# A change to a kernel

A Trainium2 kernel in raw Bass. Each change is traced through the code before it is run; then its result is given, and at the end why.

## The inputs

From the reference program:

~~~python
kernel_name = 'mk_recurrent_d1_jaxref_r4_25e84b'
~~~

The reference program's inputs, by name, type and shape:

~~~text
L0_attn_hidden_states: float32 [4, 512, 1024]
L0_attn_in_proj_w: float32 [10304, 1024]
L0_attn_conv_weight: float32 [6144, 4]
L0_attn_conv_bias: float32 [6144]
L0_attn_dt_bias: float32 [64]
L0_attn_A_log: float32 [64]
L0_attn_D: float32 [64]
L0_attn_norm_weight: float32 [4096]
L0_attn_out_proj_w: float32 [1024, 4096]
L0_ffn_W_res: float32 [16, 1024]
L0_ffn_W_pre: float32 [4, 1024]
L0_ffn_W_post: float32 [4, 1024]
L0_ffn_H_res_base: float32 [4, 4]
L0_ffn_H_pre_base: float32 [4]
L0_ffn_H_post_base: float32 [4]
L0_ffn_gate: float32 [1]
L0_ffn_W_branch: float32 [256, 256]
~~~

## The kernel

This version passes the check below. Parts that the changes do not touch are left out, as marked.

~~~python
from contextlib import ExitStack
import concourse.bass as bass
from concourse import mybir
F32 = mybir.dt.float32
F32R = mybir.dt.float32r
ALU = mybir.AluOpType
ACT = mybir.ActivationFunctionType
AX = mybir.AxisListType
P = 128
TOKENS, DM = 2048, 1024
SEQ = 512
HALF = 1024
HALVES = TOKENS // HALF
SEQS = HALF // SEQ
NT = HALF // P
CHUNKS = SEQ // P
KT = DM // P
HEADS, HD, GROUPS = 64, 64, 8
HPG = HEADS // GROUPS
GC = HPG * HD
XT = GC // P
INNER = HEADS * HD
CONV_TILES = XT + 2
TILES = CONV_TILES + XT
SLOTS = TILES * SEQS
CONV_SLOTS = CONV_TILES * SEQS
GATE_SLOTS = XT * SEQS
OT = INNER // P
STREAMS, CW = 4, 256
# ... lines 30 to 34 left out
def need(eng, sem, value):
    if isinstance(value, int) and value <= 0:
        return
    eng.wait_ge(sem, value)
def chunk_tile(k):
    return CHUNKS * (k % SEQS) + k // SEQS
class Core:
    def __init__(self, nc, ctx, dram):
        self.nc, self.dram = nc, dram
        self.phase_sems = []
        def sb(name, shape, dt=F32):
            return ctx.enter_context(nc.sbuf_tensor(name, shape, dt))
        self.bank = [ctx.enter_context(nc.psum_tensor(f"bank{i}", [P, 512], F32)) for i in range(8)]
# ... lines 48 to 63 left out
def setup_block(nc, core, mix):
    d = core.dram
    with ExitStack() as ctx:
# ... lines 67 to 72 left out
        def _(sp):
            sp.dma_start(mix.conv_w[:, :, :, :], d["conv_w"]).then_inc(loaded, 16)
            sp.dma_start(mix.norm_w[:, :, :], d["norm_w"]).then_inc(loaded, 16)
            sp.dma_start(mix.d_all[:, :], d["D"].partition_broadcast(P)).then_inc(loaded, 16)
            sp.dma_start(mix.dt_bias[:, :], d["dt_bias"]).then_inc(loaded, 16)
            sp.dma_start(mix.a_neg[:, :], d["A_log"]).then_inc(loaded, 16)
            sp.dma_start(core.gate_value[:, :], d["gate"].partition_broadcast(P)).then_inc(loaded, 16)
# ... lines 80 to 102 left out
class Mixer:
    def __init__(self, nc, ctx):
        def sb(name, shape, dt=F32):
            return ctx.enter_context(nc.sbuf_tensor(name, shape, dt))
# ... lines 107 to 118 left out
def prepare_block(nc, core, mix, half):
    d = core.dram
    bank = core.bank
    with ExitStack() as ctx:
        def sb(name, shape, dt=F32):
            return ctx.enter_context(nc.sbuf_tensor(f"{name}_{half}", shape, dt))
        def sem(name):
            return core.semaphore(f"{name}_{half}")
        base = sb("base", [P, SMALL - HEADS])
        w_branch = sb("w_branch", [P, 2, CW])
# ... lines 129 to 147 left out
        last = sb("last", [P, HEADS, NT])
# ... lines 149 to 152 left out
        mixed = sb("mixed", [P, 2, CW])
        mixed_t = sb("mixed_t", [P, 2, CW])
        branch = sb("branch", [P, NT, CW])
# ... lines 156 to 166 left out
        mix_step, mix_turned, mix_copied = sem("mix_step"), sem("mix_turned"), sem("mix_copied")
        branch_done, branch_copied, branch_stored = sem("branch_done"), sem("branch_copied"), sem("branch_stored")
        block = ctx.enter_context(nc.Block())
        @block.sync
        def _(sp):
            for t in range(NT):
                sp.dma_start(xt[:, t, :], d["x"][half * NT + t]).then_inc(x_loaded[t], 16)
                if t == 1:
                    sp.dma_start(small_raw[:, :, :], d["w_small"]).then_inc(params_loaded, 16)
                    sp.dma_start(base[:, :], d["base"].partition_broadcast(P)).then_inc(params_loaded, 16)
                    sp.dma_start(w_branch[:, :, :], d["w_branch"]).then_inc(params_loaded, 16)
            sp.wait_ge(scanned, NT + 1)
            sp.dma_start(d["last"][half], last_fm[:, :]).then_inc(last_stored, 16)
            sp.dma_start(d["cum"][half].rearrange("t h i -> h t i"),
                         cum_fm[:, :].rearrange("h (t i) -> h t i", i=P)).then_inc(cum_stored, 16)
            sp.wait_ge(last_stored, 16)
            sp.dma_start(last[:, :, :], d["last"][half].partition_broadcast(P)).then_inc(last_loaded, 16)
            sp.wait_ge(branch_copied, NT)
            sp.dma_start(d["branch"][half], branch[:, :, :]).then_inc(branch_stored, 16)
            sp.wait_ge(cum_stored, 16)
            sp.wait_ge(branch_stored, 16)
        @block.gpsimd
        def _(pool):
            for t in range(NT):
                pool.wait_ge(aggr_done, t + 1)
                pool.tensor_scalar(var_eps[:, t:t + 1], mv[:, t, 1:2], LN_EPS, None, ALU.add).then_inc(eps_done, 1)
# ... lines 193 to 196 left out
            pool.tensor_scalar(ms_eps[:, :], xsq[:, :], 1.0 / DM, RMS_EPS, ALU.mult, ALU.add).then_inc(eps_done, 1)
# ... lines 198 to 200 left out
        def _(dve):
            def split_low(n):
                t, h = divmod(n, 2)
                dve.wait_ge(hi_done, n + 1)
                dve.tensor_tensor(mix.x_lo[:, 4 * h:4 * h + 4, t * P:(t + 1) * P],
                                  bank[n % 4][:, :].rearrange("p (k c) -> p k c", c=P),
# ... lines 207 to 230 left out
            dve.tensor_scalar(pos[:, :], small[0:HEADS, :], mix.dt_bias[:, 0:1], 0.0,
                              ALU.add, ALU.max).then_inc(dt_step, 1)
            dve.wait_ge(dt_step, 2)
            dve.wait_ge(soft_step, 3)
            dve.tensor_tensor(dt_fm[:, :], pos[:, :], soft[:, :], ALU.add).then_inc(dt_step, 1)
# ... lines 236 to 239 left out
            for t in range(NT):
                dve.tensor_tensor_scan(cum_fm[:, t * P:(t + 1) * P], ones[:, :],
                                       log_decay[:, t * P:(t + 1) * P], 0.0, ALU.mult, ALU.add).then_inc(scanned, 1)
            dve.wait_ge(scanned, NT)
            dve.tensor_copy(last_fm[:, :], cum_fm[:, P - 1::P]).then_inc(scanned, 1)
            for h in range(2):
                dve.wait_ge(to_tokens, h + 1)
                dve.tensor_copy(logits[:, 4 * h:4 * h + 4, :],
                                bank[2 + h][:, 0:4 * SMALL].rearrange("p (t c) -> p t c", c=SMALL)[:, :, HEADS:]
# ... lines 249 to 254 left out
            dve.tensor_tensor(logits[:, :, :], logits[:, :, :],
                              base[:, :].unsqueeze(1).to_broadcast([P, NT, SMALL - HEADS]), ALU.add).then_inc(lg_step, 1)
# ... lines 257 to 265 left out
            dve.tensor_reduce(sm_sum[:, :, :], sm[:, :, :, :], AX.X, ALU.add).then_inc(lg_step, 1)
# ... lines 267 to 273 left out
            for t in range(NT):
                if t >= 2:
                    dve.wait_ge(mix_turned, t - 1)
                dve.tensor_scalar(mixed[:, t % 2, :], xt[:, t, 0:CW], sm[:, t, 0, 0:1], None, ALU.mult).then_inc(mix_step, 1)
                for s in range(1, STREAMS):
                    dve.wait_ge(mix_step, STREAMS * t + s)
                    dve.scalar_tensor_tensor(mixed[:, t % 2, :], xt[:, t, s * CW:(s + 1) * CW], sm[:, t, 0, s:s + 1],
                                             mixed[:, t % 2, :], ALU.mult, ALU.add).then_inc(mix_step, 1)
            dve.wait_ge(last_loaded, 16)
            dve.wait_ge(tokens_copied, 3)
            dve.tensor_tensor(mix.decay[:, :, :], last[:, :, :].rearrange("p h t -> p t h"), mix.cum[:, :, :],
                              ALU.subtract).then_inc(tables, 1)
        @block.scalar
        def _(act):
            def high(n):
                t, h = divmod(n, 2)
                act.wait_ge(turned, n + 1)
                act.activation(mix.x_hi[:, 4 * h:4 * h + 4, t * P:(t + 1) * P],
                               bank[n % 4][:, :].rearrange("p (k c) -> p k c", c=P), ACT.Copy).then_inc(hi_done, 1)
            for t in range(NT):
                act.wait_ge(xn_done, t + 1)
                act.activation(junk[:, :], xt[:, t, :], ACT.Square, accum_out=xsq[:, t:t + 1]).then_inc(sq_done, 1)
                high(2 * t)
                high(2 * t + 1)
            act.wait_ge(params_loaded, 48)
            act.activation(small_hi[:, :, :], small_raw[:, :, :], ACT.Copy).then_inc(small_step, 1)
            for s in range(SEQS):
                act.wait_ge(small_done, s + 1)
                act.activation(small[:, s * SEQ:(s + 1) * SEQ], bank[4 + s][0:SMALL, :], ACT.Copy).then_inc(small_copied, 1)
            act.wait_ge(small_copied, 2)
            act.activation(soft[:, :], small[0:HEADS, :], ACT.Abs, bias=mix.dt_bias[:, 0:1]).then_inc(soft_step, 1)
            act.wait_ge(soft_step, 1)
            act.activation(soft[:, :], soft[:, :], ACT.Exp, scale=-1.0).then_inc(soft_step, 1)
            act.wait_ge(soft_step, 2)
            act.activation(soft[:, :], soft[:, :], ACT.Ln, bias=1.0).then_inc(soft_step, 1)
            act.wait_ge(to_tokens, 4)
            act.activation(mix.dt[:, :, :], bank[0][:, :].rearrange("p (t h) -> p t h", h=HEADS), ACT.Copy).then_inc(tokens_copied, 1)
            act.activation(mix.cum[:, :, :], bank[1][:, :].rearrange("p (t h) -> p t h", h=HEADS), ACT.Copy).then_inc(tokens_copied, 1)
            act.activation(mix.exp_cum[:, :, :], bank[1][:, :].rearrange("p (t h) -> p t h", h=HEADS), ACT.Exp).then_inc(tokens_copied, 1)
            act.wait_ge(lg_step, 6)
# ... lines 314 to 326 stand in the diff
        def _(pe):
            for n in range(2 * NT):
                t, h = divmod(n, 2)
                pe.wait_ge(xn_done, t + 1)
                need(pe, lo_done, n - 3)
                for k in range(4):
                    mm = pe.transpose(bank[n % 4][:, k * P:(k + 1) * P],
                                      xt[:, t, (4 * h + k) * P:(4 * h + k + 1) * P], core.ident[:, :])
                mm.then_inc(turned, 1)
            pe.wait_ge(lo_done, 2 * NT)
            pe.wait_ge(small_step, 2)
            for s in range(SEQS):
                toks = slice(s * SEQ, (s + 1) * SEQ)
                for k in range(KT):
                    pe.matmul(bank[4 + s][0:SMALL, :], small_hi[:, k, :], mix.x_hi[:, k, toks],
                              start=(k == 0), stop=False)
                    pe.matmul(bank[4 + s][0:SMALL, :], small_hi[:, k, :], mix.x_lo[:, k, toks],
                              start=False, stop=False)
                    mm = pe.matmul(bank[4 + s][0:SMALL, :], small_lo[:, k, :], mix.x_hi[:, k, toks],
                                   start=False, stop=(k == KT - 1))
                mm.then_inc(small_done, 1)
            pe.wait_ge(small_copied, 2)
            for h in range(2):
                for t in range(4 * h, 4 * h + 4):
                    mm = pe.transpose(bank[2 + h][:, (t % 4) * SMALL:(t % 4 + 1) * SMALL],
                                      small[:, t * P:(t + 1) * P], core.ident[0:SMALL, 0:SMALL])
                mm.then_inc(to_tokens, 1)
            pe.wait_ge(dt_step, 3)
            for t in range(NT):
                mm = pe.transpose(bank[0][:, t * HEADS:(t + 1) * HEADS], dt_fm[:, t * P:(t + 1) * P],
                                  core.ident[0:HEADS, 0:HEADS])
            mm.then_inc(to_tokens, 1)
            pe.wait_ge(scanned, NT)
            for t in range(NT):
# ... lines 361 to 373 stand in the diff
                    mm = pe.matmul(bank[6 + t % 2][:, 0:CW], mixed_t[:, t % 2, c * P:(c + 1) * P],
                                   w_branch[:, c, :], start=(c == 0), stop=(c == 1))
                mm.then_inc(branch_done, 1)
START = CONV_SLOTS
MULT = CONV_SLOTS + 1
TURN = SLOTS
def mixer_block(nc, core, mix, half):
    d = core.dram
    bank_proj = core.bank[0:2]
    bank_x, bank_bg, bank_y, bank_inter, bank_state, bank_turn = core.bank[2:8]
    with ExitStack() as ctx:
        def sb(name, shape, dt=F32):
            return ctx.enter_context(nc.sbuf_tensor(f"{name}_{half}", shape, dt))
        def sem(name):
            return core.semaphore(f"{name}_{half}")
        w_raw = sb("w_raw", [P, 2, KT, P])
        w_hi = [sb(f"w_hi{i}", [P, KT, P], F32R) for i in range(2)]
        w_lo = [sb(f"w_lo{i}", [P, KT, P], F32R) for i in range(2)]
        acc = sb("acc", [P, 2, SEQ])
        th = sb("th", [P, 2, SEQ])
# ... lines 394 to 432 left out
        def groups(eng, step):
            step(0, True, False)
            step(1, False, False)
            with eng.Fori(2, GROUPS - 1) as g:
# ... lines 437 to 443 left out
        def _(sp):
            def load_w(g, m):
                n = TILES * g + m
                need(sp, w_split, n - 1)
                sp.dma_start(w_raw[:, m % 2, :, :], d["w_in"][g, m]).then_inc(w_loaded[m % 2], 16)
            def store(g, k):
                sp.wait_ge(gated, NT * g + k + 1)
                t = chunk_tile(k)
                sp.dma_start(d["y"][half, bass.ds(g * XT, XT), :, t * P:(t + 1) * P].rearrange("k p i -> p k i"),
                             yg[:, k % 2, :, :]).then_inc(stored[k % 2], 16)
            def step(g, first, last):
                for s in range(SLOTS):
                    if not first and s < NT:
                        store(g - 1, s)
                    if s % 2 == 0:
                        ahead = s // 2 + 3
                        if ahead < TILES:
                            load_w(g, ahead)
                        elif not last:
                            load_w(g + 1, ahead - TILES)
            for m in range(3):
                load_w(0, m)
            groups(sp, step)
            for k in range(NT):
                store(GROUPS - 1, k)
            for i in range(2):
                sp.wait_ge(stored[i], 16 * GROUPS * NT // 2)
        @block.gpsimd
        def _(pool):
# ... lines 473 to 477 left out
            def norm(g, k):
                pool.wait_ge(squared, NT * g + k + 1)
                pool.tensor_tensor(var_eps[:, k % 2:k % 2 + 1], ssq[:, k % 2:k % 2 + 1], eps[:, :],
                                   ALU.add).then_inc(nvar_done, 1)
# ... lines 482 to 485 left out
            def step(g, first, last):
                for s in range(SLOTS):
                    before, mult, _ = tail_of(g, s, first)
                    if mult is not None:
# ... lines 490 to 501 left out
        def _(act):
            def split_hi(g, m):
                n = TILES * g + m
                act.wait_ge(w_loaded[m % 2], 16 * ((TILES // 2) * g + m // 2 + 1))
                need(act, proj_done, SLOTS * g + 2 * (m - 1))
                act.activation(w_hi[m % 2][:, :, :], w_raw[:, m % 2, :, :], ACT.Copy).then_inc(w_hi_done, 1)
# ... lines 508 to 514 left out
            def tap_params(g):
                act.activation(tap_par[:, :, :], mix.conv_w[:, g, :, 3:5], ACT.Copy).then_inc(tap_ready, 1)
# ... lines 517 to 532 left out
            def load_cum(g, k):
                need(act, diff_done, NT * g + k - 1)
                act.dma_start(cum_b[:, k % 2, :, :],
                              d["cum"][half, chunk_tile(k), bass.ds(g * HPG, HPG), :].partition_broadcast(P)
                              ).then_inc(cum_loaded[k % 2], 16)
            def exps(g, k):
                act.wait_ge(diff_done, NT * g + k + 1)
                act.activation(attn[:, k % 2, :, :], attn[:, k % 2, :, :], ACT.Exp).then_inc(exp_done, 1)
            def b_tokens(g, k):
                act.wait_ge(bc_done, NT * g + k + 1)
                need(act, multiplied, NT * g + k - 1)
                act.activation(b_tok[:, k % 2, :], bank_bg[:, 0:P], ACT.Copy).then_inc(b_copied, 1)
            def square(g, k):
                act.wait_ge(y_done, NT * g + k + 1)
                need(act, y_turned, NT * (g - 1) + k + 1)
                act.activation(yn[:, k, :], y[:, k % 2, :], ACT.Square, scale=GC ** -0.5,
                               accum_out=ssq[:, k % 2:k % 2 + 1]).then_inc(squared, 1)
            def scale_y(g, k):
                act.wait_ge(rstd_done, NT * g + k + 1)
                act.activation(yn[:, k, :], y[:, k % 2, :], ACT.Copy, scale=rstd[:, k % 2:k % 2 + 1]).then_inc(yn_done, 1)
# ... lines 553 to 558 stand in the diff
                            tanh(g, s - 1)
                    else:
                        if s == CONV_SLOTS:
                            tanh(g, s - 1)
# ... lines 563 to 574 stand in the diff
                    if s in (4, 5):
                        load_cum(g, s - 4)
                    if START <= s:
                        k = s - START
                        exps(g, k)
                        if k < NT - 2:
                            load_cum(g, k + 2)
                        if k < MOVES:
                            b_tokens(g, k)
                        if k:
                            square(g, k - 1)
                            scale_y(g, k - 1)
            tap_params(0)
            split_hi(0, 0)
            groups(act, step)
            square(GROUPS - 1, NT - 1)
            scale_y(GROUPS - 1, NT - 1)
        @block.vector
        def _(dve):
            def split_lo(g, m):
                dve.wait_ge(w_hi_done, TILES * g + m + 1)
                need(dve, proj_done, SLOTS * g + 2 * (m - 1))
                dve.tensor_tensor(w_lo[m % 2][:, :, :], w_raw[:, m % 2, :, :], w_hi[m % 2][:, :, :].bitcast(F32),
                                  ALU.subtract).then_inc(w_split, 1)
            def conv(g, s):
                m = s // 2
                dve.wait_ge(tap_done, CONV_SLOTS * g + s + 1)
                for back in (1, 2, 3):
                    if back > 1:
                        dve.wait_ge(conv_step, 2 * (CONV_SLOTS * g + s) + back - 1)
                    dve.scalar_tensor_tensor(acc[:, s % 2, back:], bank_proj[s % 2][:, 0:SEQ - back],
                                             mix.conv_w[:, g, m, 3 - back:4 - back], acc[:, s % 2, back:],
                                             ALU.mult, ALU.add).then_inc(conv_taken if back == 3 else conv_step, 1)
            def silu(g, s):
# ... lines 609 to 614 left out
                dve.scalar_tensor_tensor(xbc[:, m, q * SEQ:(q + 1) * SEQ], th[:, s % 2, :], 1.0, acc[:, s % 2, :],
                                         ALU.add, ALU.mult).then_inc(silu_done, 1)
            def gate_silu(g, s):
# ... lines 618 to 620 left out
                dve.scalar_tensor_tensor(gate[:, t, q * SEQ:(q + 1) * SEQ], th[:, s % 2, :], 1.0,
                                         gate[:, t, q * SEQ:(q + 1) * SEQ], ALU.add, ALU.mult).then_inc(gate_done, 1)
# ... lines 623 to 643 left out
            def after_mult(g, k):
# ... lines 645 to 647 left out
                if k < SEQS:
                    dve.wait_ge(dx_done, NT * g + k + 1)
                    dve.tensor_tensor(yk, bank_y[:, :], dx[:, :], ALU.add).then_inc(y_done, 1)
# ... lines 651 to 655 left out
                if k < MOVES:
                    dve.wait_ge(state_done, MOVES * g + k - SEQS + 1)
                    dve.tensor_tensor(heads(state[:, k % 2, :]), heads(state[:, k % 2, :]), per_head(mix.exp_last, k, g),
                                      ALU.mult).then_inc(state_step, 1)
                dve.wait_ge(inter_step, at + 1)
                dve.tensor_tensor(inter[:, :], inter[:, :], bank_y[:, :], ALU.add).then_inc(inter_step, 1)
                if k < MOVES:
                    dve.wait_ge(state_step, (MOVES - SEQS) * g + k - SEQS + 1)
                    dve.tensor_tensor(state[:, k % 2, :], state[:, k % 2, :], bank_state[:, :],
                                      ALU.add).then_inc(state_done, 1)
                dve.wait_ge(inter_step, at + 2)
                dve.wait_ge(dx_done, NT * g + k + 1)
                dve.tensor_tensor(yk, inter[:, :], dx[:, :], ALU.add).then_inc(y_done, 1)
            def gate_y(g, k):
                t = chunk_tile(k)
                dve.wait_ge(y_turned, NT * g + k + 1)
                dve.wait_ge(gate_done, GATE_SLOTS * (g + 1))
                need(dve, stored[k % 2], 16 * ((NT // 2) * g + k // 2))
                dve.tensor_tensor(yg[:, k % 2, :, :], bank_turn[:, :].rearrange("p (k i) -> p k i", i=P),
                                  gate[:, :, t * P:(t + 1) * P], ALU.mult).then_inc(gated, 1)
# ... lines 676 to 681 stand in the diff
                            silu(g, s - 1)
                    else:
# ... lines 684 to 695 stand in the diff
                        gate_y(before, turn)
                    if START <= s:
                        k = s - START
                        diffs(g, k)
                        if k:
                            after_mult(g, k - 1)
                        after_start(g, k)
            split_lo(0, 0)
            groups(dve, step)
            after_mult(GROUPS - 1, NT - 1)
            for k in range(NT):
                gate_y(GROUPS - 1, k)
        @block.tensor
        def _(pe):
            def project(g, s):
                m, q = divmod(s, SEQS)
                pe.wait_ge(w_split, TILES * g + m + 1)
                if s < 2:
                    need(pe, gate_taken, GATE_SLOTS * (g - 1) + GATE_SLOTS - 1 + s)
                elif s < CONV_SLOTS + 2:
# ... lines 716 to 755 left out
            def turn(g, k):
                pe.wait_ge(yn_done, NT * g + k + 1)
                need(pe, gated, NT * g + k)
                for c in range(XT):
                    mm = pe.transpose(bank_turn[:, c * P:(c + 1) * P], yn[:, k, c * P:(c + 1) * P], core.ident[:, :])
                mm.then_inc(y_turned, 1)
            def step(g, first, last):
                for s in range(SLOTS):
                    before, mult_k, turn_k = tail_of(g, s, first)
                    project(g, s)
                    if mult_k is not None:
                        mult(before, mult_k)
                    if turn_k is not None:
                        turn(before, turn_k)
# ... lines 770 to 776 left out
            for k in range(NT):
                turn(GROUPS - 1, k)
def output_block(nc, core):
    d = core.dram
    bank = core.bank
    NS = STREAMS
    PASSES = 2 * HALVES
    ROWS = 2 * NT
    with ExitStack() as ctx:
        def sb(name, shape, dt=F32):
            return ctx.enter_context(nc.sbuf_tensor(name, shape, dt))
        def sem(name):
            return core.semaphore(name)
        y_raw = sb("y_raw", [P, 2, HALF])
        w_raw = sb("wo_raw", [P, 2, 512])
        y_hi = [sb(f"y_hi{i}", [P, HALF], F32R) for i in range(2)]
        y_lo = [sb(f"y_lo{i}", [P, HALF], F32R) for i in range(2)]
        w_hi = [sb(f"wo_hi{i}", [P, 512], F32R) for i in range(2)]
        w_lo = [sb(f"wo_lo{i}", [P, 512], F32R) for i in range(2)]
        s_sb = sb("s_sb", [P, NT, DM])
        sigm = sb("sigm", [P, 2])
        mat = sb("mat", [P, ROWS, NS, NS])
        mat_e = sb("mat_e", [P, ROWS, NS, NS])
        top = sb("top", [P, ROWS, NS])
        tot = sb("tot", [P, ROWS, NS])
        xq = sb("xq", [P, DM])
        post = sb("post", [P, NS])
        br = sb("br", [P, CW])
        xn = sb("xnq", [P, DM])
        f = sb("f", [P, DM])
        tf = sb("tf", [P, DM])
        o_sb = sb("o_sb", [P, DM])
        f_keep = sb("f_keep", [P, NT, 512])
# ... lines 810 to 822 stand in the diff
        SK_TURNS = (TURNS, (SINKHORN - 1) // 2 - TURNS)
# ... lines 824 to 830 stand in the diff
                    one(p, i, j)
                    if extra is not None:
                        extra(p, i - 1, j)
            if n < TURNS:
                with eng.Fori(1 + n, OT // 2 - 1) as i:
                    one(p, i, 0)
# ... lines 837 to 848 stand in the diff
                need(sp, k_split, OT * p + 2 * i + j - 1)
                sp.dma_start(y_raw[:, j, :], d["y"][p // 2, 2 * i + j]).then_inc(k_loaded[j], 16)
# ... lines 851 to 880 stand in the diff
            pool.wait_ge(o_stored, 16 * ROWS)
        @block.scalar
        def _(act):
            def split_hi(p, i, j):
                kk = OT * p + 2 * i + j
                act.wait_ge(k_loaded[j], 32 * ((OT // 2) * p + i + 1))
                need(act, k_done, kk - 1)
                act.activation(y_hi[j][:, :], y_raw[:, j, :], ACT.Copy)
                act.activation(w_hi[j][:, :], w_raw[:, j, :], ACT.Copy).then_inc(k_hi, 1)
            def evacuate(p):
# ... lines 891 to 900 stand in the diff
                    act.wait_ge(tile_loaded, 32 * n + 32)
                    for s in range(NS):
                        act.activation(f[:, s * CW:(s + 1) * CW], br[:, :], ACT.Copy,
                                       scale=post[:, s:s + 1]).then_inc(post_done, 1)
                if q == 1:
                    act.wait_ge(f_step, NS * NS * (n + 1))
                    act.activation(tf[:, :], f[:, :], ACT.Tanh, scale=0.5).then_inc(f_tanh, 1)
            act.activation(sigm[:, 0:1], core.gate_value[:, 0:1], ACT.Exp, scale=-1.0).then_inc(sig_exp, 1)
            act.wait_ge(guard_step, 3)
            act.activation(mat_e[:, :, :, :], mat[:, :, :, :], ACT.Exp).then_inc(guard_act, 1)
            act.wait_ge(guard_step, 4)
            act.activation(tot[:, :, :], tot[:, :, :], ACT.Ln).then_inc(guard_act, 1)
            act.wait_ge(guard_step, 7)
            act.activation(mat[:, :, :, :], mat[:, :, :, :], ACT.Exp).then_inc(guard_act, 1)
            for p in range(2):
                k_steps(act, p, split_hi)
                evacuate(p)
            tile_steps(act, 2, split_hi, tile)
            evacuate(2)
            tile_steps(act, 3, split_hi, tile)
            for t in range(NT):
                act.wait_ge(last_done, t + 1)
                act.dma_start(d["out"][NT + t][:, 512:], f_keep[:, t, :]).then_inc(last_stored[t % 2], 16)
            for i in range(2):
                act.wait_ge(last_stored[i], 16 * NT // 2)
        @block.vector
        def _(dve):
            def split_lo(p, i, j):
                kk = OT * p + 2 * i + j
                dve.wait_ge(k_hi, kk + 1)
                need(dve, k_done, kk - 1)
                dve.tensor_tensor(y_lo[j][:, :], y_raw[:, j, :], y_hi[j][:, :].bitcast(F32), ALU.subtract)
                dve.tensor_tensor(w_lo[j][:, :], w_raw[:, j, :], w_hi[j][:, :].bitcast(F32), ALU.subtract).then_inc(k_split, 1)
            def over_rows(a):
                return a.unsqueeze(3).to_broadcast([P, ROWS, NS, NS])
            def over_columns(a):
                return a.unsqueeze(2).to_broadcast([P, ROWS, NS, NS])
            by_row = mat[:, :, :, :]
            by_column = mat[:, :, :, :].rearrange("p t i j -> p t j i")
            def guarded():
# ... lines 941 to 944 left out
                dve.tensor_reduce(tot[:, :, :], mat_e[:, :, :, :], AX.X, ALU.add).then_inc(guard_step, 1)
                dve.wait_ge(guard_act, 2)
                dve.tensor_tensor(by_row, by_row, over_rows(tot[:, :, :]), ALU.subtract).then_inc(guard_step, 1)
                dve.wait_ge(guard_step, 5)
                dve.tensor_reduce(top[:, :, :], by_column, AX.X, ALU.max).then_inc(guard_step, 1)
                dve.wait_ge(guard_step, 6)
                dve.tensor_tensor(by_row, by_row, over_columns(top[:, :, :]), ALU.subtract).then_inc(guard_step, 1)
                dve.wait_ge(guard_act, 3)
                dve.tensor_reduce(tot[:, :, :], by_column, AX.X, ALU.add).then_inc(guard_step, 1)
                dve.wait_ge(guard_step, 8)
                dve.reciprocal(tot[:, :, :], tot[:, :, :]).then_inc(guard_step, 1)
                dve.wait_ge(guard_step, 9)
                dve.tensor_tensor(by_row, by_row, over_columns(tot[:, :, :]), ALU.mult).then_inc(guard_step, 1)
                dve.wait_ge(guard_step, 10)
            def iterate(n):
                for side, view, over in ((0, by_row, over_rows), (1, by_column, over_columns)):
                    at = 3 * (2 * n + side)
                    if not (isinstance(at, int) and at == 0):
                        dve.wait_ge(sk_step, at)
                    dve.tensor_reduce(tot[:, :, :], view, AX.X, ALU.add).then_inc(sk_step, 1)
                    dve.wait_ge(sk_step, at + 1)
                    dve.reciprocal(tot[:, :, :], tot[:, :, :]).then_inc(sk_step, 1)
                    dve.wait_ge(sk_step, at + 2)
# ... lines 968 to 974 stand in the diff
                                      ALU.subtract, ALU.mult).then_inc(tile_xn, 1)
                    dve.wait_ge(tile_xn, n + 1)
                    dve.wait_ge(post_done, NS * n + NS)
                if q < 2:
                    for c in (2 * q, 2 * q + 1):
                        for r in range(NS):
                            if c:
                                dve.wait_ge(f_step, NS * NS * n + NS * (c - 1) + r + 1)
                            out = f[:, r * CW:(r + 1) * CW]
                            dve.scalar_tensor_tensor(out, xn[:, c * CW:(c + 1) * CW], mat[:, n, r, c:c + 1], out,
                                                     ALU.mult, ALU.add).then_inc(f_step, 1)
                if q == 2:
                    dve.wait_ge(f_tanh, n + 1)
                    dve.scalar_tensor_tensor(tf[:, :], tf[:, :], 1.0, f[:, :], ALU.add, ALU.mult).then_inc(f_silu, 1)
                if q == 3:
                    dve.wait_ge(f_silu, n + 1)
                    if p == 2:
                        dve.scalar_tensor_tensor(tf[:, :], tf[:, :], 0.5, s_sb[:, i, :], ALU.mult,
                                                 ALU.mult).then_inc(s_mul, 1)
                    else:
                        dve.tensor_scalar(f_keep[:, i, :], tf[:, 512:], 0.5, None, ALU.mult)
                        dve.scalar_tensor_tensor(tf[:, 0:512], tf[:, 0:512], 0.5, s_sb[:, i, 0:512], ALU.mult,
                                                 ALU.mult).then_inc(s_mul, 1)
            dve.wait_ge(sig_exp, 1)
            dve.tensor_scalar(sigm[:, 0:1], sigm[:, 0:1], 1.0, None, ALU.add).then_inc(sig_step, 1)
            dve.tensor_scalar(mat[:, :, :, :], core.res_logits[:, :, :].rearrange("p t (i j) -> p t i j", j=NS),
                              1.0 / TAU, None, ALU.mult).then_inc(guard_step, 1)
            dve.wait_ge(sig_step, 1)
            dve.reciprocal(sigm[:, 0:1], sigm[:, 0:1]).then_inc(sig_step, 1)
            dve.wait_ge(sig_step, 2)
            dve.tensor_scalar(sigm[:, 1:2], sigm[:, 0:1], -1.0, 1.0, ALU.mult, ALU.add).then_inc(sig_step, 1)
            dve.wait_ge(guard_step, 1)
            guarded()
            for n in range(SK_AHEAD):
# ... lines 1009 to 1014 stand in the diff
            dve.wait_ge(res_step, 1)
# ... lines 1016 to 1024 stand in the diff
            for t in range(NT):
                dve.tensor_tensor(f_keep[:, t, :], f_keep[:, t, :], bank[t][:, :], ALU.mult).then_inc(last_mul, 1)
        @block.tensor
        def _(pe):
            def products(p, i, j, first=False, last=False):
# ... lines 1030 to 1036 stand in the diff
                    mm = pe.matmul(bank[t][:, :], y_lo[j][:, toks], w_hi[j][:, :], start=False, stop=last)
                mm.then_inc(k_done, 1)
            for p in range(PASSES):
                products(p, 0, 0, first=True)
                products(p, 0, 1)
                with pe.Fori(1, OT // 2 - 1) as i:
                    products(p, i, 0)
                    products(p, i, 1)
                products(p, OT // 2 - 1, 0)
                products(p, OT // 2 - 1, 1, last=True)
def program(nc, x, w_in, w_small, conv_w, norm_w, D, dt_bias, A_log, base, w_branch, gate, w_out, out):
    def scratch(name, shape):
        return nc.dram_tensor(name, shape, F32, kind="Internal").ap()
    dram = dict(x=x, w_in=w_in, w_small=w_small, conv_w=conv_w, norm_w=norm_w, D=D, dt_bias=dt_bias,
                A_log=A_log, base=base, w_branch=w_branch, gate=gate, w_out=w_out, out=out,
                cum=scratch("cum_scratch", (HALVES, NT, HEADS, P)), last=scratch("last_scratch", (HALVES, HEADS, NT)),
                y=scratch("y_scratch", (HALVES, OT, P, HALF)), branch=scratch("branch_scratch", (HALVES, P, NT, CW)))
    with ExitStack() as ctx:
        core = Core(nc, ctx, dram)
        with ExitStack() as inner:
            mix = Mixer(nc, inner)
# ... lines 1058 to 1065 left out
def kernel(**inputs):
# ... lines 1067 to 1083 left out
    arrays = {
# ... lines 1085 to 1093 left out
        "w_branch": a["f_W_branch"].reshape(2, P, CW).transpose(1, 0, 2),
        "gate": a["f_gate"],
        "w_out": a["out_proj_w"].reshape(2, 512, OT, P).transpose(0, 2, 3, 1),
# ... lines 1097 to 1105 left out
~~~

## The check

Each version is built for the chip and then run in the instruction-level simulator with its race detector on. The run must end, and the outputs must be finite and agree with the reference within bounds. A version can fail by a data race, a semaphore race, a deadlock, NaN or inf, wrong values, a read of memory that it has not written, or a refusal by the build. The simulator fills memory that was never written with NaN and refuses most reads of bytes that still belong to an earlier tile. The race detector takes semaphore waits and drains, with what follows from them, as order. Queue order serves between TensorE's matmuls and transposes, except in the row-tile case below; on another engine it does not order a compute instruction's write after an earlier compute instruction's read, whatever the distance. It also counts as data races, when nothing orders them, two engines on one PSUM bank and 32-partition quadrant, reads included; two matmuls from different row tiles of one tiling mode into one bank and quadrant; and two Pool instructions in which different Q7 cores both read or both write the same 16 partitions, the cores being counted from each operand's start partition. A wait on an engine's compute instruction covers its earlier compute instructions. Most reads of SBUF or PSUM bytes last written under another tensor's name are refused, padding included.

## Change 1, to the kernel above

~~~diff
--- before.py
+++ after.py
@@ -314,13 +314,15 @@
             act.activation(sm[:, :, :, :], sm[:, :, :, :], ACT.Exp).then_inc(lg_exp, 1)
             act.wait_ge(last_loaded, 16)
             act.activation(mix.exp_last[:, :, :], last[:, :, :].rearrange("p h t -> p t h"), ACT.Exp)
-            for t in range(NT):
-                act.wait_ge(mix_turned, t + 1)
-                if t >= 2:
-                    act.wait_ge(branch_done, t - 1)
-                act.activation(mixed_t[:, t % 2, :], bank[4 + t % 2][:, 0:CW], ACT.Copy).then_inc(mix_copied, 1)
-                act.wait_ge(branch_done, t + 1)
-                act.activation(branch[:, t, :], bank[6 + t % 2][:, 0:CW], ACT.Copy).then_inc(branch_copied, 1)
+            for t in range(NT + 1):
+                if t < NT:
+                    act.wait_ge(mix_turned, t + 1)
+                    if t >= 2:
+                        act.wait_ge(branch_done, t - 1)
+                    act.activation(mixed_t[:, t % 2, :], bank[4 + t % 2][:, 0:CW], ACT.Copy).then_inc(mix_copied, 1)
+                if t:
+                    act.wait_ge(branch_done, t)
+                    act.activation(branch[:, t - 1, :], bank[6 + (t - 1) % 2][:, 0:CW], ACT.Copy).then_inc(branch_copied, 1)
             act.wait_ge(tables, 1)
             act.activation(mix.decay[:, :, :], mix.decay[:, :, :], ACT.Exp).then_inc(tables, 1)
         @block.tensor
@@ -361,13 +363,17 @@
                 mm = pe.transpose(bank[1][:, t * HEADS:(t + 1) * HEADS], cum_fm[:, t * P:(t + 1) * P],
                                   core.ident[0:HEADS, 0:HEADS])
             mm.then_inc(to_tokens, 1)
-            for t in range(NT):
+            def turn_mixed(t):
                 pe.wait_ge(mix_step, STREAMS * (t + 1))
                 need(pe, mix_copied, t - 1)
                 for c in range(2):
                     mm = pe.transpose(bank[4 + t % 2][:, c * P:(c + 1) * P], mixed[:, t % 2, c * P:(c + 1) * P],
                                       core.ident[:, :])
                 mm.then_inc(mix_turned, 1)
+            turn_mixed(0)
+            for t in range(NT):
+                if t + 1 < NT:
+                    turn_mixed(t + 1)
                 pe.wait_ge(mix_copied, t + 1)
                 need(pe, branch_copied, t - 1)
                 for c in range(2):
@@ -553,6 +559,12 @@
             def step(g, first, last):
                 for s in range(SLOTS):
                     before, mult, _ = tail_of(g, s, first)
+                    if s % 2 == 0:
+                        m = s // 2 + 1
+                        if m < TILES:
+                            split_hi(g, m)
+                        elif not last:
+                            split_hi(g + 1, 0)
                     if s < CONV_SLOTS:
                         tap(g, s)
                         if s:
@@ -563,12 +575,6 @@
                         gate_in(g, s)
                         if s == CONV_SLOTS and not last:
                             tap_params(g + 1)
-                    if s % 2 == 0:
-                        m = s // 2 + 1
-                        if m < TILES:
-                            split_hi(g, m)
-                        elif not last:
-                            split_hi(g + 1, 0)
                     if mult is not None:
                         square(before, mult)
                         scale_y(before, mult)
@@ -676,6 +682,12 @@
             def step(g, first, last):
                 for s in range(SLOTS):
                     before, mult, turn = tail_of(g, s, first)
+                    if s % 2 == 0:
+                        m = s // 2 + 1
+                        if m < TILES:
+                            split_lo(g, m)
+                        elif not last:
+                            split_lo(g + 1, 0)
                     if s < CONV_SLOTS:
                         conv(g, s)
                         if s:
@@ -684,12 +696,6 @@
                         if s == CONV_SLOTS:
                             silu(g, s - 1)
                         gate_silu(g, s)
-                    if s % 2 == 0:
-                        m = s // 2 + 1
-                        if m < TILES:
-                            split_lo(g, m)
-                        elif not last:
-                            split_lo(g + 1, 0)
                     if mult is not None:
                         after_mult(before, mult)
                     if turn is not None:
@@ -810,13 +816,14 @@
         x_keep = sb("x_keep", [P, NT, 512])
         k_loaded = [sem("k_loaded0"), sem("k_loaded1")]
         k_hi, k_split, k_done = sem("k_hi"), sem("k_split"), sem("k_done")
-        evacuated = sem("evacuated")
+        evacuated = [sem("evacuated_even"), sem("evacuated_odd")]
         sig_exp, sig_step = sem("sig_exp"), sem("sig_step")
         guard_step, guard_act, sk_step, res_step = sem("guard_step"), sem("guard_act"), sem("sk_step"), sem("res_step")
         tile_loaded, post_copied = sem("tile_loaded"), sem("post_copied")
         tile_xn, post_done, f_step, f_tanh, f_silu = (sem("tile_xn"), sem("post_done"), sem("f_step"), sem("f_tanh"),
                                                       sem("f_silu"))
         s_mul, x_kept, o_done, o_stored = sem("s_mul"), sem("x_kept"), sem("o_done"), sem("o_stored")
+        o_loaded = sem("o_loaded")
         last_mul, last_done, last_stored = sem("last_mul"), sem("last_done"), [sem("last_stored0"), sem("last_stored1")]
         block = ctx.enter_context(nc.Block())
         TURNS = OT // 2 - 2
@@ -824,7 +831,8 @@
         SK_AHEAD = SINKHORN - 1 - 2 * sum(SK_TURNS)
         def k_steps(eng, p, one, extra=None):
             n = SK_TURNS[p]
-            one(p, 0, 0)
+            if p == 0:
+                one(p, 0, 0)
             one(p, 0, 1)
             with eng.Fori(1, 1 + n) as i:
                 for j in range(2):
@@ -837,12 +845,18 @@
                     one(p, i, 1)
             one(p, OT // 2 - 1, 0)
             one(p, OT // 2 - 1, 1)
+            one(p + 1, 0, 0)
         def tile_steps(eng, p, one, part):
-            with eng.Fori(0, NT) as i:
+            def turn(i, last):
                 for q in range(4):
-                    if one is not None:
-                        one(p, 2 * i + q // 2, q % 2)
-                    part((p - 2) * NT + i, i, p, q)
+                    if not (last and q == 3):
+                        one(p, 2 * i + (q + 1) // 2, (q + 1) % 2)
+                    elif p + 1 < PASSES:
+                        one(p + 1, 0, 0)
+                    part((p - 2) * NT + i, i, p, q, last)
+            with eng.Fori(0, NT - 1) as i:
+                turn(i, False)
+            turn(NT - 1, True)
         @block.sync
         def _(sp):
             def load(p, i, j):
@@ -851,30 +865,38 @@
                 sp.dma_start(w_raw[:, j, :], d["w_out"][p % 2, 2 * i + j]).then_inc(k_loaded[j], 16)
             for p in range(2):
                 k_steps(sp, p, load)
+            def load_tile(n, i, p):
+                sp.dma_start(xq[:, :], d["x"][n]).then_inc(tile_loaded, 16)
+                sp.dma_start(br[:, :], d["branch"][p - 2, :, i, :]).then_inc(tile_loaded, 16)
+            def tile(n, i, p, q, last):
+                if q == 1 and not (last and p == PASSES - 1):
+                    sp.wait_ge(tile_xn, n + 1)
+                    sp.wait_ge(post_done, NS * n + NS)
+                    load_tile(n + 1, 0 if last else i + 1, p + 1 if last else p)
+            load_tile(0, 0, 2)
             for p in range(2, PASSES):
-                tile_steps(sp, p, load, lambda n, i, p, q: None)
+                tile_steps(sp, p, load, tile)
         @block.gpsimd
         def _(pool):
-            def tile(n, i, p, q):
+            def tile(n, i, p, q, last):
                 if q:
                     return
-                pool.nop(nofuse=True)
-                pool.dma_start(xq[:, :], d["x"][n]).then_inc(tile_loaded, 16)
-                pool.dma_start(br[:, :], d["branch"][p - 2, :, i, :]).then_inc(tile_loaded, 16)
+                pool.dma_start(o_sb[:, :], d["x"][n]).then_inc(o_loaded, 16)
                 width = DM if p == 2 else 512
+                pool.wait_ge(o_loaded, 16 * n + 16)
                 if p == 3:
-                    pool.wait_ge(tile_loaded, 32 * n + 32)
-                    pool.tensor_copy(x_keep[:, i, :], xq[:, 512:]).then_inc(x_kept, 1)
+                    pool.tensor_copy(x_keep[:, i, :], o_sb[:, 512:]).then_inc(x_kept, 1)
                 pool.wait_ge(s_mul, n + 1)
-                pool.tensor_tensor(o_sb[:, 0:width], tf[:, 0:width], xq[:, 0:width], ALU.add).then_inc(o_done, 1)
+                pool.tensor_tensor(o_sb[:, 0:width], tf[:, 0:width], o_sb[:, 0:width], ALU.add).then_inc(o_done, 1)
                 pool.wait_ge(o_done, n + 1)
                 if p == 3:
                     pool.wait_ge(x_kept, i + 1)
                 pool.nop(nofuse=True)
                 pool.dma_start(d["out"][n][:, 0:width], o_sb[:, 0:width]).then_inc(o_stored, 16)
                 pool.wait_ge(o_stored, 16 * n + 16)
+                pool.nop(nofuse=True)
             for p in range(2, PASSES):
-                tile_steps(pool, p, None, tile)
+                tile_steps(pool, p, lambda p, i, j: None, tile)
             for t in range(NT):
                 pool.wait_ge(last_mul, t + 1)
                 pool.tensor_tensor(f_keep[:, t, :], f_keep[:, t, :], x_keep[:, t, :], ALU.add).then_inc(last_done, 1)
@@ -891,10 +913,10 @@
                 act.wait_ge(k_done, OT * (p + 1))
                 if p == 2:
                     act.wait_ge(s_mul, NT)
-                for t in range(NT):
+                for t in range(0, NT, 2):
                     act.activation(s_sb[:, t, (p % 2) * 512:(p % 2 + 1) * 512], bank[t][:, :],
-                                   ACT.Copy).then_inc(evacuated, 1)
-            def tile(n, i, p, q):
+                                   ACT.Copy).then_inc(evacuated[0], 1)
+            def tile(n, i, p, q, last):
                 if q == 0:
                     act.activation(post[:, :], core.h_post[:, n, :], ACT.Copy).then_inc(post_copied, 1)
                     act.wait_ge(post_copied, n + 1)
@@ -968,7 +990,11 @@
                     dve.tensor_tensor(by_row, by_row, over(tot[:, :, :]), ALU.mult).then_inc(sk_step, 1)
             def extra(p, i, j):
                 iterate(SK_AHEAD + 2 * (p * SK_TURNS[0]) + 2 * i + j)
-            def tile(n, i, p, q):
+            def evacuate(p):
+                dve.wait_ge(k_done, OT * (p + 1))
+                for t in range(1, NT, 2):
+                    dve.tensor_copy(s_sb[:, t, (p % 2) * 512:(p % 2 + 1) * 512], bank[t][:, :]).then_inc(evacuated[1], 1)
+            def tile(n, i, p, q, last):
                 if q == 0:
                     dve.wait_ge(tile_loaded, 32 * n + 32)
                     dve.tensor_scalar(xn[:, :], xq[:, :], core.mean[:, bass.ds(n, 1)], core.rstd[:, bass.ds(n, 1)],
@@ -1009,6 +1035,7 @@
                 iterate(n)
             for p in range(2):
                 k_steps(dve, p, split_lo, extra)
+                evacuate(p)
             dve.wait_ge(sk_step, 6 * (SINKHORN - 1))
             dve.wait_ge(sig_step, 3)
             dve.tensor_scalar(by_row, by_row, sigm[:, 0:1], None, ALU.mult).then_inc(res_step, 1)
@@ -1016,9 +1043,12 @@
             diag = mat[:, :, :, :].rearrange("p t i j -> p t (i j)")[:, :, 0::NS + 1]
             dve.tensor_scalar(diag, diag, sigm[:, 1:2], None, ALU.add).then_inc(res_step, 1)
             dve.wait_ge(res_step, 2)
-            dve.wait_ge(evacuated, 2 * NT)
+            dve.wait_ge(evacuated[0], NT)
+            dve.wait_ge(evacuated[1], NT)
             tile_steps(dve, 2, split_lo, tile)
-            dve.wait_ge(evacuated, 3 * NT)
+            evacuate(2)
+            dve.wait_ge(evacuated[0], 3 * NT // 2)
+            dve.wait_ge(evacuated[1], 3 * NT // 2)
             tile_steps(dve, 3, split_lo, tile)
             dve.wait_ge(k_done, OT * PASSES)
             dve.wait_ge(s_mul, ROWS)
@@ -1030,7 +1060,7 @@
                 pe.wait_ge(k_split, OT * p + 2 * i + j + 1)
                 for t in range(NT):
                     if first and p:
-                        pe.wait_ge(evacuated, NT * (p - 1) + t + 1)
+                        pe.wait_ge(evacuated[t % 2], NT // 2 * (p - 1) + t // 2 + 1)
                     toks = slice(t * P, (t + 1) * P)
                     pe.matmul(bank[t][:, :], y_hi[j][:, toks], w_hi[j][:, :], start=first, stop=False)
                     pe.matmul(bank[t][:, :], y_hi[j][:, toks], w_lo[j][:, :], start=False, stop=False)
~~~

### Trace

1. Hunks in order.
   - ACT mix loop: `branch` copy delayed one trip (banks 4-7, `mix_copied`, `branch_copied`).
   - PE: `turn_mixed(t+1)` issued before the matmuls of t (`mixed`, `mixed_t`).
   - Mixer ACT and DVE: `split_hi`/`split_lo` moved ahead of tap/conv (`w_hi`, `w_lo`, `w_raw`, `proj_done`).
   - Output: `evacuated` becomes two semaphores; `o_loaded` is new.
   - `k_steps`/`tile_steps`: first step of the next pass pulled forward; last tile peeled.
   - SP: loads `xq` and `br`. Pool: loads x into `o_sb`.
   - ACT evacuates even banks, DVE odd banks, into `s_sb`; DVE waits and PE waits renumbered.

2. Mix pipeline. Can ACT and PE block each other? PE: turn 0 (bank 4), turn 1 (bank 5), wait `mix_copied` 1, matmul in bank 6; then turn 2 waits `need(pe, mix_copied, t - 1)` = 1, which frees bank 4. ACT: copy 0, copy 1, wait `branch_done` 1, branch 0; at t=2 it waits `mix_turned` 3 and `branch_done` 1. PE at t=2 waits turn 3 (`mix_copied` 2), then `mix_copied` 3 and `branch_copied` 1, all of which ACT issues without needing branch_done 3. Last trip: t=8 on ACT waits `branch_done` 8 and copies row 7 from bank 7. `mixed_t[t%2]` is rewritten after `branch_done` t-1. DVE rewrites `mixed` after `mix_turned` t-1. Closed.

3. Mixer move. For step s=2, `split_hi(g,2)` waits `proj_done` SLOTS*g+2, projections of slots 0 and 1, which are the last users of `w_hi[0]`. Does this wait need work later in the same ACT step? Slot 1 was consumed by ACT in step 1, so it is already projected. At s=18, `split_hi(g+1,0)` needs 20g+18, again slot 17. DVE `split_lo` waits `w_hi_done`, which ACT now issues first too. Its place relative to `after_mult` and `gate_y` is unchanged, so SP stores keep their order relative to loads. The rest of `project`'s waits is left out; the printed `w_split` and `gate_taken` waits are unchanged. No cycle appears.

4. Order of the K steps. OT=32, so i runs 0..15. Pass 0: (0,0),(0,1),...,(15,1), then (1,0,0). Pass 1 starts at (0,1) and ends with (2,0,0). Tile pass, i=0: (0,1),(1,0),(1,1),(2,0). Middle, i=4: (8,1),(9,0),(9,1),(10,0). Last, i=7: (14,1),(15,0),(15,1), then (3,0,0) for p=2 and nothing for p=3. Every step occurs once, in kk order, on SP, ACT and DVE. `split_hi(p+1,0,0)` waits `k_done` 32(p+1)-1, met without the next pass, so placing it before `evacuate(p)` makes no cycle.

5. Evacuation counts. PE at p=1 waits `evacuated[t % 2]` at t//2+1: t=6 gives 4, t=7 gives 4 of the odd one. At p=3 the base is 8. Each engine adds four per pass over three passes: 12. DVE waits NT=8 before pass 2 and 12 before pass 3. The values match, and two engines work in different banks, so no PSUM collision arises; PE rewrites bank t only after its copy.

6. SP tile loads. `load_tile(n+1)` follows `tile_xn` n+1 and `post_done` 4n+4. The former orders DVE's read of `xq`, the latter ACT's reads of `br`. Both come after `tile_loaded` 32n+32 was passed, so the shared counter has only one tile's DMAs in flight. At n=7 it loads tile 8 with branch[1,:,0]; at n=15 it loads nothing. SP issues load (p,2i+1,0) before blocking, and DVE's q=0 needs only earlier loads. No deadlock.

7. Pool. `o_sb` is loaded for n, waited at `o_loaded` 16n+16, added in place, `o_done` waited, stored, `o_stored` waited. `x_keep` reads columns 512: while the add writes 0:512 in pass 3, and `x_kept` is waited before the next load. Ordered.

8. `s_sb` across passes. ACT's `evacuate(2)` carries `if p == 2: act.wait_ge(s_mul, NT)`, because pass 2 tiles read `s_sb[:, i, :]` and `evacuate(2)` rewrites columns 0:512. DVE's new `evacuate(p)` has only `dve.wait_ge(k_done, OT * (p + 1))`, then copies into `s_sb[:, t, 0:512]` for t=1,3,5,7. Does queue order serve, since DVE itself did the reads? The check says it does not order a write after an earlier read on this engine.

9. Does `k_done` 96 imply the reads ended? It needs the product of (2,15,1), so it needs `k_split` 96. That increment is in `split_lo(2,15,1)`, issued in the last tile at q=2. It covers the earlier DVE instructions, among them the q=3 reads of tiles 0..6; rows 1, 3 and 5 are therefore ordered. Tile 7's read, `dve.scalar_tensor_tensor(tf..., s_sb[:, i, :]...).then_inc(s_mul, 1)` with i=7, comes at q=3, after `split_lo(3,0,0)`, hence after `k_split` 96.

10. Could another wait cover it? After that read, DVE issues only the `k_done` wait and the copies of rows 1, 3, 5, 7. `split_lo(3,0,0)`'s own waits precede the read. The product of (3,0,0) is not part of `k_done` 96 and waits on evacuation itself. Pool and ACT wait `s_mul`, but DVE waits on nothing from them before t=7. The t=7 copy writes row 7, columns 0:512, with nothing ordering it after tile 7's read of the same bytes. Row 7 is odd, so it falls to DVE rather than to ACT with its wait. The overlap is present on every run.

11. Forecast. Counts, loads and the pipelines hold. The one fault is the unordered write-after-read on `s_sb[:, 7, 0:512]` within DVE between passes 2 and 3; the detector should report a data race before any output is compared.

Verdict before the run: it fails with a data race (chance of passing: 5 in 100).

### Result

The version failed with a data race.

~~~text
RaceCondition: Single-core race (core 0)
WRITE(f) without proper synchronization with prior op READ(f) which is DVE instruction #3888, but this WRITE is only synchronized with DVE instructions through #3887.
Prior Instruction I-17295 : DVE TensorScalarPtr wait:S[f_tanh]>=R[DVE_tmp_17144] out=[dt.float32@tf_set:[[1024, 128], [1, 1024]]] in=[dt.float32@tf_set:[[1024, 128], [1, 1024]], 1, dt.float32@f_set:[[1024, 128], [1, 1024]]] op0=AluOpType.add reverse0=False op1=AluOpType.mult reverse1=False apply_transpose=False is_tensor_scalar_addr=False is_scalar_tensor_tensor=True is_tensor_tensor_scan=False negate_second_output=False  update:S[f_silu]++1
Current Instruction I-16629 : ACT Activation wait:S[tile_loaded]>=R[Activation_tmp_16626] out=[dt.float32@f_set:[[1024, 128], [1, 256]]] in=[dt.float32@br_set:[[256, 128], [1, 256]], 0, dt.float32@post_set:[[4, 128], [1, 1]], 0] func=ActivationFunctionType.Copy  update:S[post_done]++1
~~~

## Trying a fix

The message sets ACT's write of `f`, the fill that increments `post_done`, against DVE #3888, the `f_silu` instruction reading `f`; ACT is ordered only through #3887. Before the change Pool issued the next `br` load after `o_stored`, hence after `s_mul` and `f_silu`, so `tile_loaded` protected `f`. `load_tile(n + 1, ...)` now waits only for `tile_xn` and `post_done`, both from before that read. The fill of tile n needs `f_silu` n. The same loss exposes `tf`: ACT's Tanh may overwrite it while Pool's add for tile n-1 reads, so it needs `o_done` n. Waiting at these writes keeps the early loads. Step 10's unordered write to `s_sb` row 7 is separate; DVE's `evacuate(2)` lacks ACT's `s_mul` NT wait.

~~~diff
--- before.py
+++ after.py
@@ -922,4 +922,5 @@
                     act.wait_ge(post_copied, n + 1)
                     act.wait_ge(tile_loaded, 32 * n + 32)
+                    need(act, f_silu, n)
                     for s in range(NS):
                         act.activation(f[:, s * CW:(s + 1) * CW], br[:, :], ACT.Copy,
@@ -927,4 +928,5 @@
                 if q == 1:
                     act.wait_ge(f_step, NS * NS * (n + 1))
+                    need(act, o_done, n)
                     act.activation(tf[:, :], f[:, :], ACT.Tanh, scale=0.5).then_inc(f_tanh, 1)
             act.activation(sigm[:, 0:1], core.gate_value[:, 0:1], ACT.Exp, scale=-1.0).then_inc(sig_exp, 1)
@@ -993,4 +995,6 @@
             def evacuate(p):
                 dve.wait_ge(k_done, OT * (p + 1))
+                if p == 2:
+                    dve.wait_ge(s_mul, NT)
                 for t in range(1, NT, 2):
                     dve.tensor_copy(s_sb[:, t, (p % 2) * 512:(p % 2 + 1) * 512], bank[t][:, :]).then_inc(evacuated[1], 1)
~~~

Before tile n, `f_silu` n and `o_done` n count exactly tiles 0 to n-1, so both overwritten buffers are free. Neither needs ACT work of tile n, and SP has already issued the K loads of tile n-1, so no cycle appears. `s_mul` reaches NT after tile 7, before DVE's third evacuation. The first trip waits for a register value of zero, which should pass. The remaining risk is another ordering formerly supplied by Pool's loads, or one in a left-out line. Chance of passing: 85 in 100.

The patched version passed the check.

The run confirms that the `f` race is gone and that a wait for zero on the first trip does no harm; it was not run on a chip. The patch cures the fault and keeps the early loads. The `o_done` and `s_mul` waits had no run alone, so neither is proven needed. The `s_mul` wait also holds rows 1, 3 and 5, which step 9 found ordered.

## Why change 1 failed

The rule comes from the message and from the architecture overview of the Trainium skill: engines run independently, and unsynchronised access is a hazard. ACT's furthest remaining links are the `k_loaded` and `k_done` waits in `split_hi`, which reach DVE's `split_lo` at q=2, immediately before the `f` read, and stop there. On a chip the 24 matmuls behind that `k_done` probably outlast the read, but that is timing, not order; not run.

The trace in hindsight. The outcome was reached by a wrong cause: steps 8 to 10 chose the `s_sb` row 7 copy, while the message names `f`, DVE read against ACT write.

Step 11 is false: "The one fault is the unordered write-after-read on `s_sb[:, 7, 0:512]`". The reported `f` pair is another, and by the code Pool's `tf` read against the next Tanh lost its order too. Its "Counts, loads and the pipelines hold" fails for the loads, since moving them is what took the order from `f`. Step 6 checked `xq` and `br` but not what else `tile_loaded` had protected.

The counts in steps 2 to 5 and 9 recount correctly. The `s_sb` doubt is not settled by the runs: the patched version adds `dve.wait_ge(s_mul, NT)` for p == 2, but no run had the other waits without it. Step 3 rested partly on left-out lines of `project`.

To carry over. When a load moves to another engine and starts earlier, list every buffer whose reuse the old load's completion wait had ordered, here `f` and `tf` as well as `xq` and `br`, and for each find an order that remains or add a wait.
